# A change to a kernel

A Trainium2 kernel in Tile. Each change is traced through the code before it is run; then its result is given, and at the end why.

## The inputs

From the reference program:

~~~python
kernel_name = 'mk_gnn_ffn_d1_gnn_r8_7d8d88'
~~~

The reference program's inputs, by name, type and shape:

~~~text
x: float32 [1250, 512]
src: int32 [40000]
dst: int32 [40000]
L0_gnn_W1: float32 [512, 16]
L0_gnn_b1: float32 [16]
L0_gnn_W2: float32 [16, 512]
L0_gnn_b2: float32 [512]
L0_ffn_Wr: float32 [512, 8]
L0_ffn_br: float32 [8]
L0_ffn_W1: float32 [8, 512, 256]
L0_ffn_b1: float32 [8, 256]
L0_ffn_W2: float32 [8, 256, 512]
L0_ffn_b2: float32 [8, 512]
~~~

## The kernel

This version passes the check below.

~~~python
from contextlib import ExitStack
import concourse.bass as bass
import concourse.tile as tile
from concourse import mybir
from concourse.masks import make_identity
from concourse._compat import with_exitstack
F32 = mybir.dt.float32
F32R = mybir.dt.float32r
BF16 = mybir.dt.bfloat16
F16 = mybir.dt.float16
I32 = mybir.dt.int32
AF = mybir.ActivationFunctionType
ALU = mybir.AluOpType
AX = mybir.AxisListType
PSUM = bass.MemoryType.PSUM
DRAM = bass.MemoryType.DRAM
P = 125
NT = 10
N = P * NT
NCH = 320
BLOCKS = [(0, 128, 8, 0), (128, 128, 12, 8)]
SPANS = [(0, 64, 6, 8), (64, 128, 8, 6), (128, 192, 10, 4), (192, 256, 12, 4), (256, 320, 4, 8)]
JOBS = [[(0, 0), (0, 2), (0, 4)], [(1, 0), (1, 2), (1, 4)], [(1, 6), (1, 8)], [(0, 6)], [(1, 10)]]
NREL = 20
G = 16
PADL = 6
BW = 636
D = 512
KD = D // 128
F = 16
NE = 8
H = 256
EPS = 1e-5
LNC = [(0, 500), (500, 1000), (1000, 1250)]
C_R, C_W, C_M = F, F + NE, F + NE + F + 1
NA = C_M + 1
NS = 17
NS0 = 14
KZ = 65
NX = NA - C_R
DX = D + 2
NW = D + NX
@with_exitstack
def gnn_ffn_kernel(
    ctx: ExitStack,
    tc: tile.TileContext,
    x: bass.AP,
    xT: bass.AP,
    src: bass.AP,
    dst: bass.AP,
    g_w1: bass.AP,
    g_b1: bass.AP,
    g_w2: bass.AP,
    g_b2: bass.AP,
    f_wr: bass.AP,
    f_br: bass.AP,
    f_w1: bass.AP,
    f_b: bass.AP,
    f_w2: bass.AP,
    out: bass.AP,
):
    nc = tc.nc
    V = nc.vector
    A = nc.scalar
    MM = nc.tensor.matmul
    ctx.enter_context(tc.manual_schedule())
    ctx.enter_context(nc.allow_low_precision(reason="whole numbers, exact in their types"))
    const = ctx.enter_context(tc.tile_pool(name="const", bufs=1))
    dram = ctx.enter_context(tc.tile_pool(name="dram", bufs=1, space=DRAM))
    res = ctx.enter_context(tc.tile_pool(name="res", bufs=1))
    ps = ctx.enter_context(tc.tile_pool(name="ps", bufs=1, space=PSUM))
    rp = ctx.enter_context(tc.tile_pool(name="rp", bufs=1))
    build = ExitStack()
    Cp = build.enter_context(tc.tile_pool(name="Cp", bufs=1, side="right"))
    wk = build.enter_context(tc.tile_pool(name="wk", bufs=1, side="right"))
    edges = ExitStack()
    ed = edges.enter_context(tc.tile_pool(name="ed", bufs=1, side="right"))
    first = ExitStack()
    xp = first.enter_context(tc.tile_pool(name="xp", bufs=1))
    wtile = const.tile([128, 512], BF16, name="wtile")
    V.memset(wtile, 0.0)
    act0 = const.tile([128, 1], F32, name="act0")
    V.memset(act0, 1.0)
    A.activation(act0, act0, AF.Sqrt)
    def keep_warm(dest, n):
        for _ in range(n):
            MM(dest, wtile[:, :128], wtile[:, :dest.shape[1]], start=True, stop=True)
    pwarm = ps.tile([128, 512], F32, name="pwarm", tag="A", bufs=3)
    keep_warm(pwarm, 6)
    EDGES = {"src": src, "dst": dst}
    def load_edges(i, name, b):
        m = (64 + 128 * b) % NCH
        nc.sync.dma_start(i[:, b], EDGES[name][m * P:(m + 128) * P].rearrange("(q p) -> q p", p=P))
    idx = {name: ed.tile([128, 3, P], I32, name=f"idx_{name}") for name in EDGES}
    for name in EDGES:
        load_edges(idx[name], name, 0)
    wa = const.tile([128, KD, NA], F32, name="wa")
    w17 = xp.tile([F + 1, D], F32, name="w17", tag="junk")
    nc.sync.dma_start(w17[:F], g_w2)
    nc.sync.dma_start(w17[F:], g_b2[None, :])
    nc.sync.dma_start(wa[:, :, :F], g_w1.rearrange("(k p) f -> p k f", p=128))
    nc.sync.dma_start(wa[:, :, C_R:C_W], f_wr.rearrange("(k p) e -> p k e", p=128))
    xs = xp.tile([P, NT, D], F32, name="xs")
    xTs = xp.tile([128, KD, N], F32, name="xTs")
    for name, T0, T1 in (("x", 0, 2), ("x", 2, 3), ("T", 0, 1), ("x", 3, 5), ("T", 1, 2), ("T", 2, 3)):
        if name == "x":
            for p0, p1 in ((0, 112), (112, P)):
                nc.sync.dma_start(
                    xs[p0:p1, 2 * T0:2 * T1, :].rearrange("p (T j) d -> p T (j d)", j=2),
                    x.rearrange("(T p j) d -> p T (j d)", j=2, p=P)[p0:p1, T0:T1])
            if T0 == 0:
                for b in (1, 2):
                    for e in EDGES:
                        load_edges(idx[e], e, b)
        else:
            n0, n1 = LNC[T0]
            nc.sync.dma_start(xTs[:, :, n0:n1], xT[:, :, n0:n1])
    w1 = res.tile([128, NE, KD, H], F32R, name="w1")
    for e in range(NE):
        nc.sync.dma_start(w1[:, e].bitcast(F32), f_w1[e].rearrange("(k p) h -> p k h", p=128))
    dd = dram.tile([N, DX], F32, name="dd")
    nc.sync.dma_start(dd[:, :D], x)
    ident = const.tile([128, 128], F32, name="ident")
    make_identity(nc, ident)
    iota_row = const.tile([128, 128], F32, name="iota_row")
    nc.gpsimd.iota(iota_row, pattern=[[1, 128]], base=0, channel_multiplier=0,
                   allow_small_or_imprecise_dtypes=True)
    identb = const.tile([128, 128], BF16, name="identb")
    A.copy(identb, ident)
    iota16 = ed.tile([128, 128, G], BF16, name="iota16")
    A.copy(iota16[:, :64], iota_row[:, :64, None].to_broadcast([128, 64, G]))
    nc.gpsimd.iota(iota16[:, 64:], pattern=[[1, 64], [0, G]], base=64, channel_multiplier=0,
                   allow_small_or_imprecise_dtypes=True)
    olo = [ed.tile([P, 128, G], BF16, name=f"olo{i}") for i in range(2)]
    ocb = [ed.tile([P, 120, G], BF16, name=f"ocb{i}") for i in range(2)]
    for i in range(2):
        nc.gpsimd.memset(olo[i][:, P:, :], 0.0)
    ones512 = ed.tile([128, 128], F32, name="ones512")
    nc.gpsimd.memset(ones512, 1.0 / D)
    nc.gpsimd.memset(wa[:, :, C_M:], 1.0 / D)
    one = const.tile([128, 1], F32, name="one")
    nc.gpsimd.memset(one, 1.0)
    eps = const.tile([128, 1], F32, name="eps")
    nc.gpsimd.memset(eps, EPS)
    onesb = const.tile([128, 128], BF16, name="onesb")
    nc.gpsimd.memset(onesb, 1.0)
    iota_x = ed.tile([128, BW], F16, name="iota_x")
    nc.gpsimd.iota(iota_x, pattern=[[1, BW]], base=-PADL, channel_multiplier=0,
                   allow_small_or_imprecise_dtypes=True)
    iota_p = const.tile([128, 1], F32, name="iota_p")
    nc.gpsimd.iota(iota_p, pattern=[[0, 1]], base=0, channel_multiplier=1,
                   allow_small_or_imprecise_dtypes=True)
    ta = const.tile([P, NT], F32, name="ta")
    nc.gpsimd.iota(ta.rearrange("p (T j) -> p T j", j=2), pattern=[[250, 5], [1, 2]], base=1,
                   channel_multiplier=2, allow_small_or_imprecise_dtypes=True)
    iota_s = const.tile([P, NS, NT], F32, name="iota_s")
    nc.gpsimd.iota(iota_s, pattern=[[1, NS], [0, NT]], base=0, channel_multiplier=0,
                   allow_small_or_imprecise_dtypes=True)
    iota_r = rp.tile([P, 128, NT], BF16, name="iota_r")
    nc.gpsimd.iota(iota_r, pattern=[[1, 128], [0, NT]], base=0, channel_multiplier=0,
                   allow_small_or_imprecise_dtypes=True)
    gb1 = const.tile([P, F], F32, name="gb1")
    br = const.tile([P, NE], F32, name="br")
    wraw = rp.tile([KZ, NW], F32, name="wraw")
    nc.gpsimd.memset(wraw[:, :D], 0.0)
    def late_loads():
        nc.sync.dma_start(gb1, g_b1[None, :].to_broadcast([P, F]))
        nc.sync.dma_start(br, f_br[None, :].to_broadcast([P, NE]))
        for i in range(3):
            nc.sync.dma_start(wraw[16 * i:16 * i + 16, :D], g_w2)
        for i in (48, 64):
            nc.sync.dma_start(wraw[i:i + 1, :D], g_b2[None, :])
    reset = rp.tile([P, NE, NT], BF16, name="reset")
    reset_e = rp.tile([P, NT, NE], BF16, name="reset_e")
    tri = rp.tile([P, 128], BF16, name="tri")
    ones9 = rp.tile([128, NE + 1], F32, name="ones9")
    nti = rp.tile([128, NE + 1], I32, name="nti")
    wst = rp.tile([KZ, NW], F32R, name="wst")
    wT = rp.tile([128, KD, KZ], F32, name="wT")
    z = rp.tile([P, NT, KZ], F32, name="z")
    def small_constants():
        V.tensor_scalar(tri, iota_row[:P], iota_p[:P], -1.0, op0=ALU.is_le, op1=ALU.mult)
        V.memset(reset, 1.0)
        V.memset(reset_e, 1.0)
        V.memset(ones9, 1.0)
        V.memset(nti, 0)
        V.memset(reset[:, :, 0:1], 0.0)
        V.memset(reset_e[:, :, 0:1], 0.0)
        V.memset(z[:, :, 48:KZ], 0.0)
        V.memset(z[:, :, 48:KZ:16], 1.0)
        V.memset(a2[:, :, F:], 1.0)
    def weights_turn():
        pwT = ps.tile([128, KD, KZ], F32, name="pwT", tag="A", bufs=3)
        for k in range(KD):
            nc.tensor.transpose(pwT[:, k, :], wraw[:, k * 128:(k + 1) * 128], ident[:KZ, :KZ])
        A.copy(wT, pwT)
    def weights_router():
        pwr = ps.tile([KZ, NX], F32, name="pwr", tag="A", bufs=3)
        for k in range(KD):
            MM(pwr, wT[:, k, :], wa[:, k, C_R:], start=(k == 0), stop=(k == KD - 1))
        A.copy(wraw[:, D:], pwr)
        A.copy(wst, wraw)
    def weights_low():
        V.tensor_sub(wst[32:49], wraw[32:49], wst[32:49].bitcast(F32))
    def split_index(t, i, b):
        V.tensor_scalar(t["q"][:, b], i[:, b], -124.5, 1.0 / 250, op0=ALU.add, op1=ALU.mult)
        V.tensor_scalar(t["half"][:, b], i[:, b], 1, None, op0=ALU.arith_shift_right)
        V.tensor_scalar(t["par"][:, b], i[:, b], 1, None, op0=ALU.bitwise_and)
        V.scalar_tensor_tensor(t["lo"][:, b], t["q"][:, b], -float(P), t["half"][:, b],
                               op0=ALU.mult, op1=ALU.add)
        V.scalar_tensor_tensor(t["hi"][:, b], t["q"][:, b], 2.0, t["par"][:, b], op0=ALU.mult,
                               op1=ALU.add)
    def index_tiles(pool, name):
        return {n: pool.tile([128, 3, P], dt, name=f"{n}_{name}")
                for n, dt in (("q", I32), ("half", I32), ("par", I32), ("lo", BF16), ("hi", BF16))}
    def by_edge(v, e, name, b0, b1):
        m0, m1 = 128 * b0, min(128 * b1, NCH)
        p_ = ps.tile([P, m1 - m0], v.dtype, name=f"pe_{name}{b0}", tag="m", bufs=3)
        for b in range(b0, b1):
            n = min(128, NCH - 128 * b)
            nc.tensor.transpose(p_[:, 128 * b - m0:128 * b - m0 + n], v[:n, b, :],
                                identb[:n, :n])
        A.copy(e[:, m0:m1], p_)
    def bc(v, n=F):
        return v[:, :, None].to_broadcast([P, NT, n])
    phc = res.tile([P, NT, NA], F32, name="phc")
    ss = res.tile([P, NT], F32, name="ss")
    a2 = res.tile([P, NT, F + 1], F32, name="a2")
    x1 = res.tile([P, 2, NT], F32, name="x1")
    r1 = res.tile([P, 2, NT], F32, name="r1")
    sc = res.tile([P, NT], F32, name="sc")
    dinv = r1[:, 0]
    dinv2 = res.tile([P, NT], F32, name="dinv2")
    NR = BLOCKS[-1][2] + BLOCKS[-1][3]
    C = Cp.tile([128, NR, 10, 128], BF16, name="C")
    B = [Cp.tile([128, 2, BW], BF16, name=f"B{b}") for b in range(2)]
    cnt = [Cp.tile([128, W // 2, 2], BF16, name=f"cnt{b}") for b, (_, _, W, _) in enumerate(BLOCKS)]
    flag = ed.tile([1, 1], I32, name="flag")
    found = ed.tile([128, 1], F32, name="found")
    by_src = index_tiles(ed, "f")
    dm2 = ed.tile([128, 3], I32, name="dm2")
    nd20 = ed.tile([128, 3], F32, name="nd20")
    rel10 = ed.tile([128, 3, P], BF16, name="rel10")
    cb = ed.tile([128, 3, P], BF16, name="cb")
    e_lo, e_cb, e_rel = [ed.tile([P, NCH], BF16, name=n) for n in ("e_lo", "e_cb", "e_rel")]
    def edges_split(b0, b1):
        V.tensor_scalar(dm2[:, b0:b1], idx["dst"][:, b0:b1, 0], 1, None, op0=ALU.arith_shift_right)
        split_index(by_src, idx["src"], slice(b0, b1))
        V.tensor_scalar(nd20[:, b0:b1], dm2[:, b0:b1], -20.0, None, op0=ALU.mult)
    def edges_window(b0, b1):
        for b in range(b0, b1):
            A.activation(rel10[:, b], idx["dst"][:, b], AF.Identity, scale=10.0,
                         bias=nd20[:, b:b + 1])
    def edges_lo(b0, b1):
        by_edge(by_src["lo"], e_lo, "lo", b0, b1)
    def edges_cb(b0, b1):
        V.tensor_add(cb[:, b0:b1], rel10[:, b0:b1], by_src["hi"][:, b0:b1])
    edges_split(0, 1)
    edges_window(0, 1)
    edges_lo(0, 1)
    edges_cb(0, 1)
    pw = ps.tile([128, KD, F + 1], F32, name="pw", tag="m", bufs=3)
    for k in range(KD):
        nc.tensor.transpose(pw[:, k, :], w17[:, k * 128:(k + 1) * 128], ident[:F + 1, :F + 1])
    A.copy(wa[:, :, C_W:C_M], pw)
    keep_warm(pwarm, 1)
    by_edge(cb, e_cb, "cb", 0, 1)
    keep_warm(pwarm, 3)
    pc = ps.tile([128, C_M], F32, name="pc", tag="m", bufs=3)
    for k in range(KD):
        MM(pc, ones512, wa[:, k, :C_M], start=(k == 0), stop=(k == KD - 1))
    def onehot_lo(i):
        g = G * i
        V.tensor_tensor(olo[i % 2][:, :P, :], e_lo[:, None, g:g + G].to_broadcast([P, P, G]),
                        iota16[:P, :P, :], op=ALU.is_equal)
    late_loads()
    groups = [(m, W, nb) for m0, m1, W, nb in SPANS for m in range(m0, m1, G)]
    chains = []
    def step(n):
        for _ in range(n):
            while chains:
                c = chains.pop(0)
                try:
                    next(c)
                except StopIteration:
                    continue
                chains.append(c)
                break
    def onehots(i, n):
        g, W, nb = groups[i]
        onehot_lo(i)
        step(n)
        V.tensor_tensor(ocb[i % 2][:, :10 * W, :],
                        e_cb[:, None, g:g + G].to_broadcast([P, 10 * W, G]),
                        iota16[:P, :10 * W, :], op=ALU.is_equal)
        step(n)
    def between(i):
        if i == FIRST:
            loops(0)
            psq = ps.tile([NT, P], F32, name="psq", tag="ph")
            nc.tensor.transpose(psq, x1[:, 0], ident[:P, :P])
            A.copy(sqT, psq)
        if i == FIRST + 1:
            add_b1()
        for _ in range(BETWEEN.get(i, 0)):
            next(pairs)
    def counts(i, warm=0):
        g, W, nb = groups[i]
        for s in range(0, G, nb):
            n = min(nb, G - s)
            if s == G - nb:
                between(i)
            pb = ps.tile([128, n, 10 * W], F32, name=f"pb{g}_{s}", tag="A", bufs=3)
            if s == 0:
                keep_warm(pb.rearrange("p c n -> p (c n)"), warm)
            for c in range(n):
                MM(pb[:, c, :], olo[i % 2][:, :, s + c], ocb[i % 2][:, :10 * W, s + c],
                   start=True, stop=True)
            m = g + s
            if m < 256:
                m0, _, _, r0 = BLOCKS[m // 128]
                A.copy(C[:, r0:r0 + W, :, m - m0:m - m0 + n].rearrange("p r h c -> p (r h) c"),
                       pb.rearrange("p c n -> p n c"))
            else:
                for b, (_, _, Wb, r0) in enumerate(BLOCKS):
                    A.copy(C[:, r0 + Wb - 2:r0 + Wb, :, m - 256:m - 256 + n].rearrange(
                        "p r h c -> p (r h) c"),
                        pb[:, :, 20 * b:20 * b + 20].rearrange("p c n -> p n c"))
    xw = ed.tile([NA, N], F32, name="xw")
    phs = {}
    nx0 = ed.tile([P, NT], F32, name="nx0")
    for t in range(0, NT, 2):
        nc.gpsimd.tensor_scalar(nx0[:, t:t + 2], xs[:, t:t + 2, 0], -1.0, None, op0=ALU.mult)
    def ln_w1(i):
        c, k = divmod(i, KD)
        n0, n1 = LNC[c]
        if k == 0:
            phs[c] = ps.tile([NA, 512], F32, name=f"ph{c}", tag=("ph", "pa")[c % 2])
        MM(phs[c][:, :n1 - n0], wa[:, k, :], xTs[:, k, n0:n1], start=(k == 0), stop=(k == KD - 1))
        if k == KD - 1:
            A.copy(xw[:, n0:n1], phs[c][:, :n1 - n0])
    def ln_turn():
        pt = ps.tile([P, NT, NA], F32, name="pt", tag="pa")
        for t in range(NT):
            nc.tensor.transpose(pt[:, t, :], xw[:, t * P:t * P + P], ident[:NA, :NA])
        A.copy(phc, pt)
    junk = xp.tile([P, D], F32, name="junk", tag="junk")
    def ln_square(t):
        A.activation(junk, xs[:, t, :], AF.Square, bias=nx0[:, t:t + 1], accum_out=ss[:, t:t + 1])
    dmB = ed.tile([128, 2, 2], F32, name="dmB")
    def count_rel(b, pcnt):
        m0, n, W, r0 = BLOCKS[b]
        ohr = ed.tile([P, W, 128], BF16, name=f"ohr{b}", tag=("t0f", "ohr")[b])
        for w0, w1_, c0, c1, m, v0 in ((0, W - 2, 0, 128, m0, 0), (W - 2, W, 64, 128, m0, W - 2),
                                      (W - 2, W, 0, 64, 256 - 0, 2 * b)):
            nw, nc_ = w1_ - w0, c1 - c0
            V.tensor_tensor(
                ohr[:, w0:w1_, c0:c1].rearrange("p w (g i) -> p w g i", i=G),
                e_rel[:, m + c0:m + c1].rearrange("p (g i) -> p g i", i=G)[:, None].to_broadcast(
                    [P, nw, nc_ // G, G]),
                iota16[:P, 10 * v0:10 * (v0 + nw):10, None, :].to_broadcast([P, nw, nc_ // G, G]),
                op=ALU.is_equal)
        for r in range(W):
            MM(pcnt[:, r0 + r:r0 + r + 1], ohr[:, r, :], onesb[:P, :1], start=True, stop=True)
        A.copy(cnt[b].rearrange("p r j -> p (r j)"), pcnt[:, r0:r0 + W])
        for i in range(2):
            V.tensor_scalar(B[b][:, i], iota_x, dmB[:, b, i:i + 1], None, op0=ALU.is_equal)
    def place(b, r, t):
        o = PADL + P * t - r // 2
        return B[b][:, int(r == BLOCKS[b][2] - 2), o:o + 128]
    def degree(pdeg, t):
        ops = [(b, r) for job in JOBS for b, r in job]
        for i, (b, r) in enumerate(ops):
            MM(pdeg[:, t, :], place(b, r, t), cnt[b][:, r // 2, :], start=(i == 0),
               stop=(i == len(ops) - 1))
    h3 = [p.tile([P, NT, 3, F], BF16, name=f"h3_{i}") for i, p in enumerate((ed, wk))]
    hf = wk.tile([P, NT, F], F32, name="hf")
    rest = wk.tile([P, NT, F], F32, name="rest")
    b1t = ed.tile([NT, NT, F], F32, name="b1t")
    nc.gpsimd.affine_select(
        out=b1t, in_=gb1[:NT, None, :].to_broadcast([NT, NT, F]), compare_op=ALU.is_equal,
        fill=0.0, base=0, pattern=[[-1, NT], [0, F]], channel_multiplier=1)
    sqT = ed.tile([NT, P], F32, name="sqT")
    pa = {}
    sums = {}
    def first_parts():
        yield V.tensor_add(dm, phc[:, :, C_M], nx0)
        yield V.tensor_mul(dm, dm, dm)
        yield V.scalar_tensor_tensor(ss, dm, -float(D), ss, op0=ALU.mult, op1=ALU.add)
        yield A.activation(x1[:, 1], ss, AF.Sqrt, scale=1.0 / D, bias=eps[:P])
        yield
        yield V.reciprocal(r1, x1)
        yield V.tensor_mul(sc, r1[:, 0], r1[:, 1])
        V.tensor_mul(h3[0][:, :, 0, :], phc[:, :, :F], bc(sc))
        yield V.tensor_mul(hf, phc[:, :, :F], bc(sc))
        yield V.tensor_sub(rest, hf, h3[0][:, :, 0, :])
        yield V.tensor_copy(h3[0][:, :, 1, :], rest)
        yield V.tensor_sub(h3[0][:, :, 2, :], rest, h3[0][:, :, 1, :])
        V.tensor_mul(dinv2, dinv, dinv)
    def window_sums(layer, q, cuts=(0, NT)):
        for _ in window_pairs(layer, (q,), cuts):
            pass
    def window_pairs(layer, jobs, cuts=(0, NT)):
        for q in jobs:
            py = sums[q] = ps.tile([128, 6, 3, F], F32, name=f"py{layer}_{q}", tag="m", bufs=3)
            for h0, h1 in zip(cuts, cuts[1:]):
                for i, (b, r) in enumerate(JOBS[q]):
                    for j in range(2):
                        for h in range(h0, h1):
                            MM(py[:, 2 * i + j].rearrange("p c f -> p (c f)"),
                               C[:P, BLOCKS[b][3] + r + j, h, :],
                               h3[layer][:, h].rearrange("p c f -> p (c f)"),
                               start=(h == 0 and i == 0 and j == 0), stop=(h == NT - 1),
                               skip_group_check=True)
                    yield
    def window_parts(layer, q, py):
        nr = 2 * len(JOBS[q])
        y = wk.tile([128, 6, F], F32, name=f"y{layer}_{q}", tag="y", bufs=5)
        y3 = wk.tile([128, 6, 3, F], BF16, name=f"y3{layer}_{q}", tag="y3", bufs=5)
        yield V.tensor_reduce(y[:, :nr], py[:, :nr].rearrange("p r c f -> p r f c"), axis=AX.X,
                              op=ALU.add)
        yield V.tensor_copy(y3[:, :nr, 0, :], y[:, :nr])
        yield V.tensor_sub(y[:, :nr], y[:, :nr], y3[:, :nr, 0, :])
        yield V.tensor_copy(y3[:, :nr, 1, :], y[:, :nr])
        yield V.tensor_sub(y3[:, :nr, 2, :], y[:, :nr], y3[:, :nr, 1, :])
        ready.append((layer, q, y3))
    ready = []
    def put_together():
        for layer, q, y3 in ready:
            for i, (b, r) in enumerate(JOBS[q]):
                for t in range(5):
                    MM(pa[layer][:, t].rearrange("p j c f -> p (j c f)"), place(b, r, t),
                       y3[:, 2 * i:2 * i + 2].rearrange("p j c f -> p (j c f)"), start=False,
                       stop=(q == len(JOBS) - 1 and i == len(JOBS[q]) - 1), skip_group_check=True)
        ready.clear()
    def loops(layer):
        pa[layer] = ps.tile([128, 5, 2, 3, F], F32, name=f"pa{layer}", tag="pa")
        MM(pa[layer].rearrange("p t j c f -> p (t j c f)"), identb[:P],
           h3[layer].rearrange("p t c f -> p (t c f)"), start=True, stop=False,
           skip_group_check=True)
    def add_b1():
        MM(pa[0][:P].rearrange("p t j c f -> p (t j) c f")[:, :, 0, :], sqT, b1t, start=False,
           stop=False, skip_group_check=True)
    HALVES = (slice(0, 6), slice(6, NT))
    def halves(*ops):
        for op in ops:
            for h in HALVES:
                op(h)
    def layer_sums(layer):
        def op(h):
            V.tensor_reduce(hf[:, h], pa[layer][:P].rearrange("p t j c f -> p (t j) f c")[:, h],
                            axis=AX.X, op=ALU.add)
        return op
    dm = ed.tile([P, NT], F32, name="dm")
    LN = {3: (0, 1), 4: (2, 3), 5: (4,), 6: (5,), 7: (6,), 8: (7,), 9: (8,), 10: (9, 10), 11: (11,)}
    FIRST = 15
    BETWEEN = {15: 1}
    PAIRS = {16: 2, 17: 2, 18: 2, 19: 1}
    SQUARES = {0: (1,), 1: (2,), 2: (3,), 3: (4, 5, 6), 4: (7,), 5: (8,), 6: (9,)}
    WARM = (2, 2, 4, 6, 0, 0, 0, 0, 0, 0, 0, 0, 3, 3, 3, 3, 1, 0, 0, 0)
    pairs = window_pairs(0, (0, 1, 2))
    keep_warm(pwarm, 4)
    ln_square(0)
    for i in range(len(groups)):
        onehots(i, 1 if i < 12 else 2)
        if i == 1:
            edges_split(1, 3)
            V.tensor_sub(wa[:, :, :C_M], wa[:, :, :C_M],
                         pc[:, None, :].to_broadcast([128, KD, C_M]))
        if i == 12:
            ln_turn()
        if i == 1:
            edges_window(1, 3)
        counts(i, WARM[i])
        for t in SQUARES.get(i, ()):
            ln_square(t)
        for k in LN.get(i, ()):
            ln_w1(k)
        if i == 2:
            edges_lo(1, 3)
            edges_cb(1, 3)
            by_edge(rel10, e_rel, "rel", 0, 3)
            by_edge(cb, e_cb, "cb", 1, 3)
            V.tensor_copy(dmB, dm2[:, :2, None].to_broadcast([128, 2, 2]))
            for b in range(2):
                V.tensor_scalar(dmB[:64, b, 1:], dm2[:64, 2:], float(b - BLOCKS[b][2] // 2 + 1),
                                None, op0=ALU.add)
            pcnt = ps.tile([128, NREL], F32, name="pcnt", tag="m", bufs=3)
        if i in (3, 4):
            count_rel(i - 3, pcnt)
        if i == 7:
            V.tensor_reduce(found, pcnt, axis=AX.X, op=ALU.add)
            pv = ps.tile([1, 1], F32, name="pv", tag="m", bufs=3)
            MM(pv, found, one, start=True, stop=True)
        if i == 9:
            V.tensor_scalar(flag, pv, -1.0, float(NCH * P), op0=ALU.mult, op1=ALU.add)
        if i == 6:
            pdeg = ps.tile([128, 5, 2], F32, name="pdeg", tag="m", bufs=3)
            for t in range(5):
                degree(pdeg, t)
            A.activation(x1[:, 0], pdeg[:P].rearrange("p t j -> p (t j)"), AF.Sqrt, bias=one[:P])
        if i == 13:
            general = nc.values_load(flag[0:1, 0:1], min_val=0, max_val=NCH * P)
        if i == 12:
            chains.append(first_parts())
            first.close()
            wp = ctx.enter_context(tc.tile_pool(name="wp", bufs=1, reuse_waits="tile"))
            w2 = wp.tile([128, NE, 2, D], F32R, name="w2")
            for e in range(NE):
                nc.sync.dma_start(w2[:, e].bitcast(F32),
                                  f_w2[e].rearrange("(m p) o -> p m o", p=128))
        for _ in range(PAIRS.get(i, 0)):
            next(pairs)
    chains += [window_parts(0, q, sums[q]) for q in range(2)]
    step(99)
    for q in (3, 4):
        window_sums(0, q)
    edges.close()
    hp = ctx.enter_context(tc.tile_pool(name="hp", bufs=1, reuse_waits="tile"))
    w1h = hp.tile([128, NE, KD, H], F32R, name="w1h")
    w2h = hp.tile([128, NE, 2, D], F32R, name="w2h")
    W = ((w1, w1h), (w2, w2h))
    def less_high(layer, *es):
        w, wh = W[layer - 1]
        for e in es:
            A.activation(wh[:, e], w[:, e].bitcast(F32), AF.Copy, scale=-1.0)
    def low(layer, *es):
        w, wh = W[layer - 1]
        for e in es:
            nc.gpsimd.dma_start(w[:, e].bitcast(F32), wh[:, e].bitcast(F32), accum_op=ALU.add)
    def low_here(layer, *es):
        w, wh = W[layer - 1]
        for e in es:
            V.tensor_add(w[:, e], w[:, e].bitcast(F32), wh[:, e].bitcast(F32))
    def split(layer, *es):
        for e in es:
            less_high(layer, e)
            low(layer, e)
    split(1, 0, 1)
    put_together()
    split(1, 2, 3)
    chains += [window_parts(0, q, sums[q]) for q in range(2, len(JOBS))]
    step(99)
    put_together()
    weights_turn()
    less_high(2, 4)
    weights_router()
    split(1, 4, 5, 6, 7)
    split(2, 0, 1, 2)
    less_high(2, 3)
    small_constants()
    pwarm = ps.tile([128, 512], F32, name="pwarm1", tag="A", bufs=3)
    keep_warm(pwarm, 6)
    def scaled(dest):
        return lambda h: V.scalar_tensor_tensor(
            dest[:, h], hf[:, h], 0.0,
            dinv2[:, h, None].to_broadcast([P, h.stop - h.start, F]), op0=ALU.max, op1=ALU.mult)
    halves(layer_sums(0), scaled(rest), scaled(h3[1][:, :, 0, :]),
           lambda h: V.tensor_sub(rest[:, h], rest[:, h], h3[1][:, h, 0, :]),
           lambda h: V.tensor_copy(h3[1][:, h, 1, :], rest[:, h]),
           lambda h: V.tensor_sub(h3[1][:, h, 2, :], rest[:, h], h3[1][:, h, 1, :]))
    window_sums(1, 0, (0, 6, NT))
    loops(1)
    for q in range(1, len(JOBS)):
        window_sums(1, q)
    for q in range(len(JOBS)):
        chains.append(window_parts(1, q, sums[q]))
        if q == 0:
            low_here(2, 4)
            weights_low()
        step(2 if q > 1 else 4)
    step(99)
    put_together()
    halves(layer_sums(1), lambda h: V.tensor_mul(
        a2[:, h, :F], hf[:, h], dinv[:, h, None].to_broadcast([P, h.stop - h.start, F])))
    pwarm = ps.tile([128, 512], F32, name="pwarm2", tag="A", bufs=3)
    keep_warm(pwarm, 4)
    def general_path():
        with ExitStack() as gs:
            ga = gs.enter_context(tc.tile_pool(name="ga", bufs=1))
            gw = gs.enter_context(tc.tile_pool(name="gw", bufs=2))
            eg = {}
            for name in ("src", "dst"):
                i = ga.tile([128, 3, P], I32, name=f"gidx_{name}")
                for b in range(3):
                    load_edges(i, name, b)
                t = index_tiles(ga, f"g{name}")
                split_index(t, i, slice(0, 3))
                eg[name] = []
                for v in ("lo", "hi"):
                    e = ga.tile([P, NCH], F32, name=f"ge_{v}{name}")
                    by_edge(t[v], e, f"g{v}{name}", 0, 3)
                    eg[name].append(e)
            def onehots(name, m, dt):
                lo, hi = eg[name]
                o = gw.tile([P, P], dt, name=f"o{name}{m}", tag=f"o{name}{dt}")
                V.tensor_scalar(o, iota_row[:P, :P], lo[:, m:m + 1], None, op0=ALU.is_equal)
                oh = gw.tile([P, NT], dt, name=f"oh{name}{m}", tag=f"oh{name}{dt}")
                V.tensor_scalar(oh, iota_row[:P, :NT], hi[:, m:m + 1], None, op0=ALU.is_equal)
                return o, oh
            pdeg = ps.tile([P, NT], F32, name="gpdeg", tag="ph")
            for m in range(NCH):
                o, oh = onehots("dst", m, BF16)
                MM(pdeg, o, oh, start=(m == 0), stop=(m == NCH - 1))
            gd = ga.tile([P, NT], F32, name="gd")
            V.tensor_scalar(gd, pdeg, 1.0, None, op0=ALU.add)
            A.activation(gd, gd, AF.Sqrt)
            V.reciprocal(gd, gd)
            V.tensor_mul(sc, gd, r1[:, 1])
            hs = ga.tile([P, NT, F], F32, name="ghs")
            V.tensor_mul(hs, phc[:, :, :F], bc(sc))
            h3 = ga.tile([P, NT, 3, F], BF16, name="gh3")
            rest = ga.tile([P, NT, F], F32, name="grest")
            for layer in range(2):
                V.tensor_copy(h3[:, :, 0, :], hs)
                V.tensor_sub(rest, hs, h3[:, :, 0, :])
                V.tensor_copy(h3[:, :, 1, :], rest)
                V.tensor_sub(h3[:, :, 2, :], rest, h3[:, :, 1, :])
                acc = ps.tile([P, NT, F], F32, name=f"gacc{layer}", tag="pa")
                for m in range(NCH):
                    o, oh = onehots("src", m, BF16)
                    pT = ps.tile([P, P], BF16, name=f"pT{layer}_{m}", tag="m", bufs=3)
                    nc.tensor.transpose(pT, o, identb[:P, :P])
                    oT = gw.tile([P, P], BF16, name=f"oT{layer}_{m}", tag="oT")
                    A.copy(oT, pT)
                    pg = ps.tile([P, NT, 3 * F], F32, name=f"pg{layer}_{m}", tag="A", bufs=3)
                    MM(pg.rearrange("p t f -> p (t f)"), oT, h3.rearrange("p t c f -> p (t c f)"),
                       start=True, stop=True)
                    pick = gw.tile([P, NT, 3 * F], F32, name=f"pick{layer}_{m}", tag="pick", bufs=1)
                    V.tensor_mul(pick, pg, bc(oh, 3 * F))
                    msg = gw.tile([P, F], F32, name=f"msg{layer}_{m}", tag="msg")
                    V.tensor_reduce(msg, pick.rearrange("p t (c f) -> p f c t", c=3), axis=AX.XY,
                                    op=ALU.add)
                    od, odh = onehots("dst", m, F32)
                    put = gw.tile([P, NT, F], F32, name=f"put{layer}_{m}", tag="put")
                    V.tensor_mul(put, bc(odh), msg[:, None, :].to_broadcast([P, NT, F]))
                    MM(acc.rearrange("p t f -> p (t f)"), od, put.rearrange("p t f -> p (t f)"),
                       start=(m == 0), stop=(m == NCH - 1))
                V.tensor_add(hs, acc, hs)
                V.tensor_mul(hs, hs, bc(gd))
                if layer == 0:
                    V.tensor_add(hs, hs, gb1[:, None, :].to_broadcast([P, NT, F]))
                    V.scalar_tensor_tensor(hs, hs, 0.0, bc(gd), op0=ALU.max, op1=ALU.mult)
            V.tensor_copy(a2[:, :, :F], hs)
    build.close()
    with tc.If(general > 0):
        general_path()
    fa = ctx.enter_context(tc.tile_pool(name="fa", bufs=1, reuse_waits="tile"))
    route = ExitStack()
    rt = route.enter_context(tc.tile_pool(name="rt", bufs=1, side="right", reuse_waits="tile"))
    MASK = -4096
    pwarm = ps.tile([128, 512], F32, name="pwarm3", tag="A", bufs=3)
    keep_warm(pwarm, 2)
    halves(
        lambda h: V.tensor_scalar(
            z[:, h, :64].rearrange("p t (i f) -> p t i f", f=32)[:, :, :, :F].bitcast(I32),
            a2[:, h, None, :F].to_broadcast([P, h.stop - h.start, 2, F]).bitcast(I32), MASK, None,
            op0=ALU.bitwise_and),
        lambda h: V.tensor_sub(z[:, h, F:32], a2[:, h, :F], z[:, h, :F]))
    zT = rt.tile([KZ, NT, P], F32R, name="zT")
    pax = ps.tile([P, NT, NX], F32, name="pax", tag="pa")
    def turn_z(t0, t1, copy):
        pz = ps.tile([KZ, 4, P], F32, name=f"pzT{t0}", tag="m", bufs=3)
        for t in range(t0, t1):
            nc.tensor.transpose(pz[:, t - t0, :], z[:, t, :], ident[:P, :P])
        copy(zT[:, t0:t1, :], pz[:, :t1 - t0, :])
    xd = rt.tile([P, NT, D], F32, name="xd")
    def add_d(t, engine):
        po = ps.tile([P, D], F32, name=f"pz{t}", tag="A", bufs=3)
        MM(po, zT[:, t, :], wst[:, :D], start=True, stop=True)
        (A.copy if engine is A else V.tensor_copy)(xd[:, t, :], po)
        if t % 2:
            nc.gpsimd.dma_start(
                dd[125 * (t - 1):125 * (t + 1), :D].rearrange("(p j) d -> p j d", j=2),
                xd[:, t - 1:t + 1, :], accum_op=ALU.add)
    turn_z(0, 2, A.copy)
    turn_z(2, 6, V.tensor_copy)
    add_d(0, A)
    add_d(1, V)
    turn_z(6, 10, A.copy)
    add_d(2, A)
    add_d(3, A)
    for t in range(NT):
        MM(pax[:, t, :], zT[:, t, :], wst[:, D:], start=True, stop=True)
    st = rt.tile([P, NT, 2], F32, name="st")
    qf = rt.tile([P, NT, F + 2], F32, name="qf")
    V.tensor_copy(qf[:, :, F + 1], ss)
    V.scalar_tensor_tensor(qf[:, :, :F + 1], phc[:, :, C_W:C_M], 2.0, pax[:, :, NE:NE + F + 1],
                           op0=ALU.mult, op1=ALU.add)
    lg = rt.tile([P, NT, NE], F32, name="lg")
    V.tensor_add(lg, pax[:, :, :NE], phc[:, :, C_R:C_W])
    V.tensor_mul(qf[:, :, :F + 1], qf[:, :, :F + 1], a2)
    V.tensor_add(st[:, :, 0], pax[:, :, NX - 1], phc[:, :, C_M])
    sd = rt.tile([P, NT], F32, name="sd")
    V.tensor_reduce(sd, qf, axis=AX.X, op=ALU.add)
    A.activation(sd, sd, AF.Sqrt, scale=1.0 / D, bias=eps[:P])
    add_d(4, A)
    V.reciprocal(st[:, :, 1], sd)
    for j in range(2):
        nc.sync.dma_start(dd[:, D:].rearrange("(T p j) d -> j p T d", p=P, j=2)[j],
                          st.rearrange("p (T j) d -> j p T d", j=2)[j])
    for t in range(5, NT):
        add_d(t, A)
    less_high(2, 5, 6, 7)
    low(2, 3)
    bs = rt.tile([P, NT, NE], F32, name="bs")
    V.tensor_mul(bs, br[:, None, :].to_broadcast([P, NT, NE]), bc(sd, NE))
    V.tensor_add(lg, lg, bs)
    best = rt.tile([P, NT], F32, name="best")
    V.tensor_reduce(best, lg, axis=AX.X, op=ALU.max)
    key = rt.tile([P, NT, NE], F32, name="key")
    V.tensor_tensor(key, lg, bc(best, NE), op=ALU.is_equal)
    seen = rt.tile([P, NT, NE], F32, name="seen")
    V.tensor_tensor_scan(seen.rearrange("p t e -> p (t e)"),
                         reset_e.rearrange("p t e -> p (t e)"),
                         key.rearrange("p t e -> p (t e)"), 0.0, op0=ALU.mult, op1=ALU.add)
    mask = rt.tile([P, NE, NT], BF16, name="mask")
    V.scalar_tensor_tensor(mask.rearrange("p e t -> p t e"), seen, 1.0, key, op0=ALU.is_equal,
                           op1=ALU.mult)
    run = rt.tile([P, NE, NT], BF16, name="run")
    V.tensor_tensor_scan(run.rearrange("p e t -> p (e t)"), reset.rearrange("p e t -> p (e t)"),
                         mask.rearrange("p e t -> p (e t)"), 0.0, op0=ALU.mult, op1=ALU.add)
    prk = ps.tile([128, NE, NT], F32, name="prk", tag="m", bufs=3)
    MM(prk.rearrange("p e t -> p (e t)"), onesb[:P], run.rearrange("p e t -> p (e t)"),
       start=True, stop=False)
    MM(prk.rearrange("p e t -> p (e t)"), tri, mask.rearrange("p e t -> p (e t)"),
       start=False, stop=True)
    pn = ps.tile([128, NE], F32, name="pn", tag="m", bufs=3)
    MM(pn, onesb[:P], run[:, :, NT - 1], start=True, stop=True)
    mine = rt.tile([P, NE, NT], F32, name="mine")
    V.tensor_mul(mine, prk[:P], mask)
    rk = rt.tile([P, NT], F32, name="rk")
    V.tensor_reduce(rk, mine.rearrange("p e t -> p t e"), axis=AX.X, op=ALU.add)
    V.tensor_scalar(nti[:, 1:], pn, 63.5, 1.0 / 128, op0=ALU.add, op1=ALU.mult)
    rki = rt.tile([P, NT], I32, name="rki")
    V.tensor_scalar(rki, rk, -63.5, 1.0 / 128, op0=ALU.add, op1=ALU.mult)
    base = rt.tile([128, NE + 1], F32, name="base")
    V.tensor_tensor_scan(base, ones9, nti, 0.0, op0=ALU.mult, op1=ALU.add)
    slb = rt.tile([P, NT], BF16, name="slb")
    V.scalar_tensor_tensor(slb, rki, -128.0, rk, op0=ALU.mult, op1=ALU.add)
    V.tensor_mul(mine, base[:P, :NE, None].to_broadcast([P, NE, NT]), mask)
    ohr = rt.tile([P, 128, NT], F16, name="ohr")
    V.tensor_tensor(ohr, slb[:, None, :].to_broadcast([P, 128, NT]), iota_r, op=ALU.is_equal)
    sl = rt.tile([P, NT], F32, name="sl")
    V.tensor_reduce(sl, mine.rearrange("p e t -> p t e"), axis=AX.X, op=ALU.add)
    ge = rt.tile([128, NS, NE], F32, name="ge")
    V.tensor_tensor(ge, iota_row[:, :NS, None].to_broadcast([128, NS, NE]),
                    base[:, None, 1:].to_broadcast([128, NS, NE]), op=ALU.is_ge)
    V.tensor_add(sl, sl, rki)
    ej = rt.tile([128, NS], F32, name="ej")
    V.tensor_reduce(ej, ge, axis=AX.X, op=ALU.add)
    oht = rt.tile([P, NS, NT], F32, name="oht")
    V.tensor_tensor(oht, sl[:, None, :].to_broadcast([P, NS, NT]), iota_s, op=ALU.is_equal)
    V.tensor_scalar(ej, ej, float(NE - 1), None, op0=ALU.min)
    tv = rt.tile([P, NS, NT], F16, name="tv")
    V.tensor_mul(tv, oht, ta[:, None, :].to_broadcast([P, NS, NT]))
    ptk = ps.tile([128, NS], F32, name="ptk", tag="m", bufs=3)
    for t in range(NT):
        MM(ptk, ohr[:, :, t], tv[:, :, t], start=(t == 0), stop=(t == NT - 1))
    pwarm = ps.tile([128, 512], F32, name="pwarm4", tag="A", bufs=3)
    keep_warm(pwarm, 16)
    gix = fa.tile([128, NS], I32, name="gix")
    V.tensor_scalar(gix, ptk, -1.0, 0.0, op0=ALU.add, op1=ALU.max)
    eji = fa.tile([1, NS + 3], I32, name="eji")
    V.tensor_copy(eji[:, :NS], ej[0:1])
    V.tensor_copy(eji[:, NS:NS + 1], base[0:1, NE:])
    emp = rt.tile([128, NS], F32, name="emp")
    V.tensor_scalar(emp, ptk, 0.0, 8192.0, op0=ALU.is_equal, op1=ALU.mult)
    six = fa.tile([128, NS], I32, name="six")
    V.scalar_tensor_tensor(six, ptk, -1.0, emp, op0=ALU.add, op1=ALU.add)
    route.close()
    fp = ctx.enter_context(tc.tile_pool(name="fp", bufs=2, side="right", reuse_waits="tile"))
    ejs = fa.tile([1, NS], I32, name="ejs")
    scatters = []
    S = {}
    def gather(j):
        S["xg", j] = fa.tile([128, DX], F32, name=f"xg{j}", tag="xg", bufs=6)
        nc.gpsimd.indirect_dma_start(
            out=S["xg", j], out_offset=None, in_=dd,
            in_offset=bass.IndirectOffsetOnAxis(ap=gix[:, j:j + 1], axis=0))
    def biases(j):
        e = nc.sync.value_load((eji if j == 0 else ejs)[0:1, j:j + 1], min_val=0, max_val=NE - 1)
        S["b", j] = fa.tile([128, H + D], F32, name=f"b{j}", tag="b", bufs=4)
        nc.sync.dma_start(S["b", j], f_b[bass.ds(e, 1)].to_broadcast([128, H + D]))
    def norm(j, parts=1):
        xg = S["xg", j]
        S["xn", j] = fp.tile([128, D], F32, name=f"xn{j}", tag="xn", bufs=3)
        for i in range(parts):
            c = slice(i * D // parts, (i + 1) * D // parts)
            V.tensor_scalar(S["xn", j][:, c], xg[:, c], xg[:, D:D + 1], xg[:, D + 1:],
                            op0=ALU.subtract, op1=ALU.mult)
        if j == 0:
            V.tensor_copy(ejs, eji[:, :NS])
    def add_b2(j):
        xg = S["xg", j][:, :D]
        V.tensor_add(xg, xg, S["b", j][:, H:])
    def load_e(j):
        S["e", j] = nc.values_load(eji[0:1, j:j + 1], engines=(mybir.EngineType.PE,), min_val=0,
                                   max_val=NE - 1, skip_runtime_bounds_check_because=(
                                       "it is the least of a count and NE - 1"))
    def turn_x(j, parts=1):
        S["xT", j] = xT_ = fp.tile([128, 3, KD, 128], F32R, name=f"xT{j}", tag="xT")
        n = KD // parts
        for i in range(parts):
            pt = ps.tile([128, n, 128], F32, name=f"pt{j}_{i}", tag="A", bufs=3)
            for k in range(n):
                c = (i * n + k) * 128
                nc.tensor.transpose(pt[:, k, :], S["xn", j][:, c:c + 128], ident)
            r = slice(i * n, (i + 1) * n)
            A.copy(xT_[:, 0, r], pt)
            V.tensor_sub(xT_[:, 2, r], pt, xT_[:, 0, r].bitcast(F32))
    def turn_sign(j):
        A.activation(S["xT", j][:, 1], S["xT", j][:, 0].bitcast(F32), AF.Copy, scale=-1.0)
    def layer1(j, between=None):
        p1 = ps.tile([128, H], F32, name=f"p1{j}", tag="m", bufs=3)
        for i, w in enumerate((w1h, w1, w1h)):
            for k in range(KD):
                MM(p1, S["xT", j][:, i, k, :], w[:, bass.ds(S["e", j], 1), k, :],
                   start=(i == 0 and k == 0), stop=(i == 2 and k == KD - 1))
            if i == 0 and between:
                between()
        S["h", j] = fp.tile([128, H], F32, name=f"h{j}", tag="h")
        V.tensor_sub(S["h", j], p1, S["b", j][:, :H])
    def turn_h(j):
        p_ = ps.tile([128, 2, 128], F32, name=f"ph{j}", tag="m", bufs=3)
        for m in range(2):
            nc.tensor.transpose(p_[:, m, :], S["h", j][:, m * 128:(m + 1) * 128], ident)
        S["hT", j] = hT = fp.tile([128, 3, 2, 128], F32R, name=f"hT{j}", tag="hT")
        A.activation(hT[:, 0], p_, AF.Relu, scale=-1.0)
        V.scalar_tensor_tensor(hT[:, 2], p_, 0.0, hT[:, 0].bitcast(F32), op0=ALU.min, op1=ALU.add)
        A.activation(hT[:, 1], hT[:, 0].bitcast(F32), AF.Copy, scale=-1.0)
    def layer2(j, after=None, between=None, columns=D):
        hT = S["hT", j]
        ot = fp.tile([128, D], F32, name=f"ot{j}", tag="ot", bufs=3)
        for c in range(0, D, columns):
            cs = slice(c, c + columns)
            p2 = ps.tile([128, columns], F32, name=f"p2{j}_{c}", tag="A", bufs=3)
            for i, w in enumerate((w2, w2h, w2h)):
                for m in range(2):
                    MM(p2, hT[:, i, m, :], w[:, bass.ds(S["e", j], 1), m, cs],
                       start=(i == 0 and m == 0), stop=(i == 2 and m == 1))
                if i == 0 and c == 0 and after:
                    after()
                if i == 1 and between:
                    between()
            V.tensor_add(ot[:, cs], S["xg", j][:, cs], p2)
        s_ = nc.gpsimd.indirect_dma_start(
            out=out, out_offset=bass.IndirectOffsetOnAxis(ap=six[:, j:j + 1], axis=0),
            in_=ot, in_offset=None, bounds_check=N - 1, oob_is_err=False)
        for o in scatters:
            tc.declare_no_dep(s_.ins, o.ins, reason="rows of other tokens")
        scatters.append(s_)
    def ffn(j0, j1):
        def on(f, j, **k):
            if j0 <= j < j1:
                f(j, **k)
        for j in range(j0 - 5, j1):
            on(gather, j + 5)
            if j + 3 == 0:
                low_here(2, 5, 6, 7)
            if j0 < j < j1 - 1:
                turn_h(j)
            on(norm, j + 3, parts=1 + (j + 3 == 0))
            on(biases, j + 3)
            if j < j0:
                on(load_e, j + 3)
            if j + 1 > j0:
                on(turn_x, j + 2)
                on(turn_sign, j + 2)
                on(layer1, j + 1, between=(lambda: turn_h(j)) if j == j0 else None)
            elif j + 1 == j0:
                layer1(j0, between=lambda: turn_x(j0 + 1))
                turn_sign(j0 + 1)
            elif j + 2 == j0:
                turn_x(j0, parts=2)
                turn_sign(j0)
            on(add_b2, j + 1)
            after = (lambda: load_e(j + 3)) if j + 3 < j1 else None
            if j == j1 - 2:
                layer2(j, between=lambda: turn_h(j + 1))
            elif j == j1 - 1:
                layer2(j, columns=D // 2)
            else:
                on(layer2, j, after=after)
    ffn(0, NS0)
    more = nc.values_load(eji[0:1, NS:NS + 1], min_val=0, max_val=NS)
    with tc.If(more > NS0):
        ffn(NS0, NS)
_INS = [
    "x", "xT", "src", "dst", "L0_gnn_W1", "L0_gnn_b1", "L0_gnn_W2", "L0_gnn_b2", "L0_ffn_Wr",
    "L0_ffn_br", "L0_ffn_W1", "L0_ffn_b", "L0_ffn_W2",
]
def kernel(**inputs):
    import numpy as np
    import concourse.bacc as bacc
    from concourse.bass_utils import run_bass_kernel_spmd
    nc = bacc.Bacc("TRN2", target_bir_lowering=False, num_devices=1)
    x = np.asarray(inputs["x"]).reshape(5, P, 2, KD, 128)
    inputs = dict(inputs, xT=x.transpose(4, 3, 0, 2, 1).reshape(128, KD, NT * P),
                  L0_ffn_b=np.concatenate([np.asarray(inputs["L0_ffn_b1"]),
                                           np.asarray(inputs["L0_ffn_b2"])], axis=1))
    arrays, args = {}, []
    for name in _INS:
        a = np.ascontiguousarray(inputs[name])
        arrays[f"in_{name}"] = a
        args.append(nc.dram_tensor(f"in_{name}", a.shape, mybir.dt.from_np(a.dtype),
                                   kind="ExternalInput").ap())
    out = nc.dram_tensor("out", (N, D), F32, kind="ExternalOutput").ap()
    with tile.TileContext(nc) as tc:
        gnn_ffn_kernel(tc, *args, out)
    r = run_bass_kernel_spmd(nc, [arrays], core_ids=[0])
    return r.results[0]["out"]
~~~

## The check

Each version is built for the chip and then run in the instruction-level simulator with its race detector on. The run must end, and the outputs must be finite and agree with the reference within bounds. A version can fail by a data race, a semaphore race, a deadlock, NaN or inf, wrong values, a read of memory that it has not written, or a refusal by the build. The simulator fills memory that was never written with NaN and refuses most reads of bytes that still belong to an earlier tile. Tile gives a tile its slot at its first write; tiles of one tag take their slots in the order in which the code first writes them, while other ready work may be reordered; a deadlock over slots is found when the kernel is built.

## Change 1, to the kernel above

~~~diff
--- before.py
+++ after.py
@@ -86,7 +86,7 @@
         for _ in range(n):
             MM(dest, wtile[:, :128], wtile[:, :dest.shape[1]], start=True, stop=True)
     pwarm = ps.tile([128, 512], F32, name="pwarm", tag="A", bufs=3)
-    keep_warm(pwarm, 6)
+    keep_warm(pwarm, 7)
     EDGES = {"src": src, "dst": dst}
     def load_edges(i, name, b):
         m = (64 + 128 * b) % NCH
@@ -94,6 +94,9 @@
     idx = {name: ed.tile([128, 3, P], I32, name=f"idx_{name}") for name in EDGES}
     for name in EDGES:
         load_edges(idx[name], name, 0)
+    for b in (1, 2):
+        for name in EDGES:
+            load_edges(idx[name], name, b)
     wa = const.tile([128, KD, NA], F32, name="wa")
     w17 = xp.tile([F + 1, D], F32, name="w17", tag="junk")
     nc.sync.dma_start(w17[:F], g_w2)
@@ -108,10 +111,6 @@
                 nc.sync.dma_start(
                     xs[p0:p1, 2 * T0:2 * T1, :].rearrange("p (T j) d -> p T (j d)", j=2),
                     x.rearrange("(T p j) d -> p T (j d)", j=2, p=P)[p0:p1, T0:T1])
-            if T0 == 0:
-                for b in (1, 2):
-                    for e in EDGES:
-                        load_edges(idx[e], e, b)
         else:
             n0, n1 = LNC[T0]
             nc.sync.dma_start(xTs[:, :, n0:n1], xT[:, :, n0:n1])
@@ -259,16 +258,20 @@
     edges_window(0, 1)
     edges_lo(0, 1)
     edges_cb(0, 1)
-    pw = ps.tile([128, KD, F + 1], F32, name="pw", tag="m", bufs=3)
-    for k in range(KD):
-        nc.tensor.transpose(pw[:, k, :], w17[:, k * 128:(k + 1) * 128], ident[:F + 1, :F + 1])
-    A.copy(wa[:, :, C_W:C_M], pw)
-    keep_warm(pwarm, 1)
+    keep_warm(pwarm, 2)
     by_edge(cb, e_cb, "cb", 0, 1)
-    keep_warm(pwarm, 3)
-    pc = ps.tile([128, C_M], F32, name="pc", tag="m", bufs=3)
-    for k in range(KD):
-        MM(pc, ones512, wa[:, k, :C_M], start=(k == 0), stop=(k == KD - 1))
+    keep_warm(pwarm, 4)
+    def weights_centered():
+        pw = ps.tile([128, KD, F + 1], F32, name="pw", tag="m", bufs=3)
+        for k in range(KD):
+            nc.tensor.transpose(pw[:, k, :], w17[:, k * 128:(k + 1) * 128],
+                                ident[:F + 1, :F + 1])
+        A.copy(wa[:, :, C_W:C_M], pw)
+        pc = ps.tile([128, C_M], F32, name="pc", tag="m", bufs=3)
+        for k in range(KD):
+            MM(pc, ones512, wa[:, k, :C_M], start=(k == 0), stop=(k == KD - 1))
+        V.tensor_sub(wa[:, :, :C_M], wa[:, :, :C_M],
+                     pc[:, None, :].to_broadcast([128, KD, C_M]))
     def onehot_lo(i):
         g = G * i
         V.tensor_tensor(olo[i % 2][:, :P, :], e_lo[:, None, g:g + G].to_broadcast([P, P, G]),
@@ -465,13 +468,13 @@
         onehots(i, 1 if i < 12 else 2)
         if i == 1:
             edges_split(1, 3)
-            V.tensor_sub(wa[:, :, :C_M], wa[:, :, :C_M],
-                         pc[:, None, :].to_broadcast([128, KD, C_M]))
         if i == 12:
             ln_turn()
         if i == 1:
             edges_window(1, 3)
         counts(i, WARM[i])
+        if i == 2:
+            weights_centered()
         for t in SQUARES.get(i, ()):
             ln_square(t)
         for k in LN.get(i, ()):
~~~

### Trace

1. The hunks, in order.
- Hunk 1: `keep_warm(pwarm, 6)` becomes 7. One more matmul into `pwarm` (PSUM tag "A", bufs=3).
- Hunk 2: the loads of `idx[name][:, b]` for b = 1, 2 now follow block 0 on the sync queue.
- Hunk 3: the same four loads leave the `xs` loop.
- Hunk 4: `pw`, its transposes, `A.copy(wa[:, :, C_W:C_M], pw)`, `pc` and its matmuls move into `weights_centered()`, joined by the `tensor_sub` on `wa`. The warm counts 1 and 3 become 2 and 4. Touched: tag "m" (bufs=3), `w17` (tag "junk", pool `xp`, bufs=1), `wa`.
- Hunk 5: the `tensor_sub` leaves i == 1. `weights_centered()` is called at i == 2, after `counts(2, WARM[2])` and before `SQUARES[2]`.

2. Warm-up counts. Each matmul reads `wtile`, written by `V.memset(wtile, 0.0)`, and has `start=True, stop=True` into 512 fp32 columns, one bank. `pwarm` gets its last write at `keep_warm(pwarm, 4)` before the loop, and no result of it is read. The extra instructions only lengthen the TensorE queue.

3. Edge loads. `m = (64 + 128 * b) % NCH` gives 64, 192 and 0 for b = 0, 1, 2, so the rows are 64..192, 192..320 and 0..128, all inside 320 rows of 125. Each load writes its own slice `i[:, b]` of a [128, 3, 125] tile. The first reader of b = 1, 2 is `edges_split(1, 3)` at i == 1, after the loads in code order in both versions. Tile derives the waits from these accesses, and the data is identical.

4. Readers of `wa`. With F = 16 and NE = 8: C_R = 16, C_W = 24, C_M = 41, NA = 42. Columns 24..41 are written only by `A.copy(wa[:, :, C_W:C_M], pw)`. Does any read come before the moved write? The first reader outside the helper is `ln_w1`, and `LN` starts at key 3, after i == 2. `weights_router` reads much later. The `tensor_sub` follows the `pc` matmuls inside the helper. The centring is applied once and precedes `ln_w1(0)`.

5. Tag "m", three slots, in code order after the change: `pe_lo0`, `pe_cb0`, then at i == 2 `pw`, `pc`, `pe_lo1`, `pe_rel0`, `pe_cb1`, `pcnt`. `pw` takes the third slot. `pc` needs the slot of `pe_lo0`, whose reader `A.copy(e[:, m0:m1], p_)` came early. `pe_lo1` needs the slot of `pe_cb0`, also copied early. `pe_rel0` needs `pw`, released by its copy into `wa`. `pe_cb1` needs `pc`, released by the `tensor_sub`. Each reader is written before the tile that wants its slot, so this tag alone forms no cycle, provided the `pw` transposes can run.

6. Tag "junk". Two tiles of pool `xp` (bufs=1) carry it:
`w17 = xp.tile([F + 1, D], F32, name="w17", tag="junk")`
`junk = xp.tile([P, D], F32, name="junk", tag="junk")`
They share one slot of 2 KiB per partition. `w17` is written first, by the two DMAs from `g_w2` and `g_b2`, so it takes the slot. It keeps the slot until its last access, the four transposes `w17[:, k * 128:(k + 1) * 128]`. `junk` is first written by `ln_square(0)`, just before the group loop.

In the passing version the four transposes stand before `ln_square(0)`: the slot is released, then taken. After the change, `ln_square(0)`, `ln_square(1)` (i = 0) and `ln_square(2)` (i = 1) are all written before the transposes at i == 2. The first write of `junk` now has to wait for instructions written later. Can those transposes run while `ln_square(0)` is still waiting?

7. The two queues under `tc.manual_schedule()`, in the order the code writes them.
ScalarE: the copy into `e_cb`, `ln_square(0)`, then the `A.copy(C[...], pb...)` instructions of `counts(0)`, `ln_square(1)`, `edges_window(1, 3)`, the copies of `counts(1)`, and so on.
TensorE: the warm-ups, the matmuls of `counts(0)`, `counts(1)`, `counts(2)`, then the `w17` transposes.
The Trainium skill, "PSUM — Partial Sum Buffer", states that the ScalarE queue is strict FIFO and that matmuls start in program order. The Trainium skill, "TensorE: Matmul & The Clock Gate", describes a transpose as a matmul with a mode set, so it falls under the same order.

Group 0 is (m = 0, W = 6, nb = 8): s = 0 and 8 give `pb0_0` and `pb0_8`, each [128, 8, 60] fp32, 480 columns. Tag "A" has three slots:
- `pwarm` holds slot 1 and is released after its last warm-up.
- `pb0_0` and `pb0_8` take slots 2 and 3.
- Group 1: `pb16_0` takes the slot of `pwarm`.
- `pb16_8` needs the slot of `pb0_0`, whose last reader is the ScalarE copy into `C`.

That copy stands behind `ln_square(0)`. The cycle closes: `ln_square(0)` waits for the release of `w17`. That release waits for the transposes. The transposes stand behind the matmuls into `pb16_8`. Those wait for the copy of `pb0_0`, which stands behind `ln_square(0)`.

8. Could reordering break the cycle? The body of `manual_schedule` is not printed. The kernel places instructions by hand (`step`, `between`, the `WARM` counts), which suggests that code order is queue order. A scheduler free to pull the transposes ahead of `counts(1)` would find them ready: `w17` and `ident` are written, and the third slot of "m" is free, since `pw` follows only `pe_lo0` and `pe_cb0`. Deferring the squares past the copies would also work, because `ss` is first read in `first_parts` at i == 12. Under such reordering the values would be right. Under code order, the cycle of step 7 holds on every run.

9. Stale bytes as an alternative. If `junk` overwrote the slot first, the transposes would read bytes of another tile. Tile gives the slot to `junk` only after the release of `w17`, which depends on all its accessors, so the write is held rather than performed. The conflict appears as a wait.

10. Remaining places. `first.close()` at i == 12 comes after both users of the tag. No SBUF tile is added or resized. The operands of the moved instructions are unchanged: `tensor_sub` has one PSUM input (`pc`) and one SBUF input, and the transpose writes fp32 into PSUM, 4 × 17 columns within a bank.

11. Weighing. Hunks 1 to 3 and the order of accesses to `wa` close cleanly. The one fault is the single "junk" slot: `w17` is now read after `junk` is first written, and ScalarE and TensorE wait on each other through tag "A". A deadlock over slots is found at build, before any simulation could show a stale read. The forecast is a deadlock. A pass remains possible only if the schedule moves the transposes ahead or defers the squares.

Verdict before the run: it deadlocks (chance of passing: 10 in 100).

### Result

The version deadlocked.

~~~text
DeadlockException: Deadlock detected!
Tile pb16_8_305 (needed by I-306, InstMatmult from kernel.py::320) is waiting for a slot of tag 'A' of pool 'ps' (bufs=3); all of that tag's slots are held by pb0_0_259, pb0_8_271, pb16_0_293.
Tile junk_242 (needed by I-256, InstActivation from kernel.py::352) is waiting for a slot of tag 'junk' (without tag= or offset=, a tile's tag is its name) of pool 'xp' (bufs=1); all of that tag's slots are held by w17_105.
If the tiles on a line above must be live at the same time, raise bufs= for their tag or give some of them another tag.
  line 912, in kernel: with tile.TileContext(nc) as tc:
~~~

## Trying a fix

Step 7 found this cycle. The message's first line is its tag "A" half: pb16_8_305 waits behind pb0_0_259, pb0_8_271 and pb16_0_293. The second is its "junk" half: activation I-256 waits for w17_105. Giving w17 its own tag ends that sharing and keeps the deferral.

~~~diff
--- before.py
+++ after.py
@@ -99,5 +99,5 @@
             load_edges(idx[name], name, b)
     wa = const.tile([128, KD, NA], F32, name="wa")
-    w17 = xp.tile([F + 1, D], F32, name="w17", tag="junk")
+    w17 = xp.tile([F + 1, D], F32, name="w17")
     nc.sync.dma_start(w17[:F], g_w2)
     nc.sync.dma_start(w17[F:], g_b2[None, :])
~~~

With separate slots, ln_square(0) need not wait for the late transposes, so the copies into C can release tag "A". The new cost is 2048 bytes per partition in xp while ed is open: about 44.6 + 46.9 thousand bytes. The later wp and hp need 98,304 beside the same other pools and already fit, so space should hold. Tag "m" closes by step 5. A hidden order fault remains a small risk. Chance of passing: 93 in 100.

The patched version passed the check.

The run confirms that a slot of its own for `w17` cures the fault, with no added order and the deferred centring kept. It gives up 2048 bytes per partition of `xp`. The pass shows that the pools fit, not the forecast's byte counts, and it tests the other hunks only together. The patched version was not run on a chip.

## Why change 1 failed

The rule is Tile's: with one slot for a tag, the first write of a later tile waits for the last access of the tile written before it. In the passing kernel the transposes into `pw`, the last readers of `w17`, stood before `ln_square(0)`, the first write of `junk`. That order freed the slot in time.

On a chip. The build stops while the instructions are being ordered, so no program exists and nothing reaches a chip.

The trace in hindsight. Steps 6 and 7 decided it, and both hold. One detail of step 8 is false: `first_parts()` is only appended to `chains` at i == 12, and its read of `ss` is written by `step` inside `onehots` at i == 13. One detail of step 4 is false as well: columns 24 to 40 of `wa` are written not only by `A.copy(wa[:, :, C_W:C_M], pw)` but also by the `tensor_sub` on `wa[:, :, :C_M]`, and column 41 is written by the memset of `wa[:, :, C_M:]`. Neither detail touches the cycle.

Step 8 rested on the unprinted `manual_schedule` and left open whether code order is queue order. The result settles that doubt for this version: the schedule did not break the cycle by pulling the transposes ahead or by deferring the squares. It also bears out step 9: the conflict appeared as a wait, not as a stale read. The patched version, which keeps the rest of the change, agrees in the simulator with what steps 2 to 5 conclude.

To carry over. When a change moves the last reader of a tile later, list the other tiles that share its tag and check whether the tile that takes its slot next is now first written before that reader. With bufs=1 that is the next tile of the tag; with more slots it may be a later one. If so, and `tc.manual_schedule()` fixes the order, follow each engine's queue in code order to see whether the reader stands behind work that needs the waiting engine, such as PSUM slots freed by its copies.
